# A change to a kernel

A Trainium2 kernel in raw Bass. Each change is traced through the code before it is run; then its result is given, and at the end why.

## The inputs

From the reference program:

~~~python
kernel_name = 'mk_audio_tower_d1_tok_audfeat256_r4_011a84'
~~~

The reference program's inputs, by name, type and shape:

~~~text
x: float32 [8, 375, 64]
L0_tok_l_in_w: float32 [192, 64]
L0_tok_l_in_b: float32 [192]
L0_tok_l_out_w: float32 [64, 64]
L0_tok_l_out_b: float32 [64]
L0_tok_ln1_g: float32 [64]
L0_tok_ln1_b: float32 [64]
L0_tok_ff_w1: float32 [256, 64]
L0_tok_ff_b1: float32 [256]
L0_tok_ff_w2: float32 [64, 256]
L0_tok_ff_b2: float32 [64]
L0_tok_ln2_g: float32 [64]
L0_tok_ln2_b: float32 [64]
L0_tok_m_in_w: float32 [192, 64]
L0_tok_m_in_b: float32 [192]
L0_tok_m_out_w: float32 [64, 64]
L0_tok_m_out_b: float32 [64]
L0_attn_W_Q: float32 [64, 64]
L0_attn_W_K: float32 [64, 64]
L0_attn_W_V: float32 [64, 64]
L0_ffn_Wq_pk: float32 [64, 512]
L0_ffn_pk_keys: float32 [2, 64, 8, 32]
L0_ffn_Wq: float32 [64, 512]
L0_ffn_keys_table: float32 [32768, 64]
L0_ffn_values_table: float32 [32768, 64]
L0_ffn_Wo: float32 [512, 64]
~~~

## The kernel

This version passes the check below. Parts that the changes do not touch are left out, as marked.

~~~python
from contextlib import ExitStack
import concourse.bass as bass
from concourse import mybir
import numpy as np
ALU = mybir.AluOpType
# ... lines 6 to 11 stand in the diff
NPAIR = B // 2
KSIZE = 32
LOUT = L - KSIZE + 1
# ... lines 15 to 18 left out
H = 8
DH = D // H
# ... lines 21 to 23 left out
NT = len(TT)
DFF = 4 * D
NKEY = 64
TOPK = 16
DKEY = 32
NCH = NKEY * NKEY // 128
NCAND = 100
NEG = -3.0e38
FAR = -30000.0
# ... lines 33 to 35 left out
for _n, _w in (("dft", XCH * 2 * NF), ("pe", S), ("eye", 128), ("mean", 128), ("batch_head", 2 * H), ("rot", 128),
# ... lines 37 to 50 left out
def audio_tower(nc, consts, xrows, xcols, weights, biases, pkw, wq, wo, tables, out):
    with ExitStack() as ctx:
        def sb(name, shape, dt=F32):
            return ctx.enter_context(nc.sbuf_tensor(name, shape, dt))
        ps = ctx.enter_context(nc.psum_tensor("ps", [128, 8, 512], F32))
# ... lines 56 to 61 left out
        def const(name):
            return cst[:, CONST[name][0]:CONST[name][1]]
# ... lines 64 to 70 left out
def token_mixer(nc, ps, hT, const, weight, bias, epst, cst, wts, bia, consts, xrows, xcols, weights, biases):
    with ExitStack() as ctx:
        def sb(name, shape, dt=F32):
            return ctx.enter_context(nc.sbuf_tensor(name, shape, dt))
        def sem(name):
            return ctx.enter_context(nc.semaphore(name))
# ... lines 77 to 111 left out
        s_const, s_dft, s_sel, s_x, s_xT, s_w = sem("s_const"), sem("s_dft"), sem("s_sel"), sem("s_x"), sem("s_xT"), sem("s_w")
        dft_done, sq_done, power_done, amp_done = sem("dft_done"), sem("sq_done"), sem("power_done"), sem("amp_done")
        last_done, src_done = sem("last_done"), sem("src_done")
        qk_mm, v_mm, q_ready, k_ready, v_ready = sem("qk_mm"), sem("v_mm"), sem("q_ready"), sem("k_ready"), sem("v_ready")
        qz_ready, score_done, max_done, ebias_done = sem("qz_ready"), sem("score_done"), sem("max_done"), sem("ebias_done")
        exp_done, ptr_done, pt0_ready, pt1_ready = sem("exp_done"), sem("ptr_done"), sem("pt0_ready"), sem("pt1_ready")
        rz_ready, pn_ready, pv_done, oT_ready = sem("rz_ready"), sem("pn_ready"), sem("pv_done"), sem("oT_ready")
        proj_mm, res_done = sem("proj_mm"), sem("res_done")
        mean_mm, cen_done, sqr_done, var_mm, rstd_done, norm_done, gain_done, ln_done = (
            sem("mean_mm"), sem("cen_done"), sem("sqr_done"), sem("var_mm"), sem("rstd_done"), sem("norm_done"),
            sem("gain_done"), sem("ln_done"))
        ff1_mm, relu_done, ff2_mm = sem("ff1_mm"), sem("relu_done"), sem("ff2_mm")
        kv2_mm, q2_mm, kv2_ready, q2_ready, q2z_ready = sem("kv2_mm"), sem("q2_mm"), sem("kv2_ready"), sem("q2_ready"), sem("q2z_ready")
        s2_mm, soft2, p2_mm, p2T_ready, o2_mm, om_done, o2_ready, tau_mm = (
            sem("s2_mm"), sem("soft2"), sem("p2_mm"), sem("p2T_ready"), sem("o2_mm"), sem("om_done"), sem("o2_ready"), sem("tau_mm"))
        plus_done, tau_step, win_step, tsum_step, mix_done = sem("plus_done"), sem("tau_step"), sem("win_step"), sem("tsum_step"), sem("mix_done")
        zero_done, vz_zeroed, kp_ready, vz_ready, log_done = sem("zero_done"), sem("vz_zeroed"), sem("kp_ready"), sem("vz_ready"), sem("log_done")
        AHEAD = {pt0_ready: 1, pt1_ready: 1, pv_done: 1, oT_ready: 2}
# ... lines 130 to 132 left out
        with nc.Block() as block:
            @block.sync
            def _(sp_):
                for count, n in AHEAD.items():
                    sp_.sem_inc(count, n)
# ... lines 138 to 147 left out
            def _(pool):
# ... lines 149 to 154 left out
                def feed_values(par, p):
                    for kt, (k0, kn) in enumerate(QT):
                        blocks = vz[0:kn, par, kt, :].rearrange("p (h x) -> p h x", h=H)
                        for b2 in range(2):
# ... lines 159 to 161 left out
                            nc.gpsimd.tensor_copy(blocks[:, :, c0:c0 + DH], v.rearrange("p (h d) -> p h d", h=H)).then_inc(vz_ready, 1)
# ... lines 163 to 183 left out
            def _(pe):
                def layer_norm(k, x, ready, n_ready, n):
                    for g in range(2):
                        pe.wait_ge(ready, n_ready + g)
                        nc.tensor.matmul(ps[:, g, 0:2 * S], const("mean"), x[:, two[g], :], start=True, stop=True).then_inc(mean_mm, 1)
                    for g in range(2):
                        pe.wait_ge(sqr_done, 2 * k + g + 1)
                        nc.tensor.matmul(ps[:, 2 + g, 0:2 * S], const("mean"), sqr[:, two[g], :], start=True, stop=True).then_inc(var_mm, 1)
# ... lines 192 to 229 left out
                def values(k, par, t):
# ... lines 231 to 234 left out
                    for j in range(4):
                        for kt, (k0, kn) in enumerate(QT):
                            at = 128 * (4 * hf + j) + 64 * b2
# ... lines 238 to 318 left out
            def _(act):
# ... lines 320 to 339 left out
                nc.scalar.activation(vt[0:95, :, :], ps[0:95, 0:2, :], ACT.Copy).then_inc(v_ready, 1)
                def exponentials(t):
                    hf, n = t % 2, QT[t // 4][1]
                    for j in range(4):
                        a = nc.scalar.activation(P[0:n, t % 4, j, :], ps[0:n, 2 * hf + j // 2, (j % 2) * S:(j % 2 + 1) * S],
                                                 ACT.Exp, bias=ebias[0:n, hf, j:j + 1], scale=DH ** -0.5,
                                                 accum_out=Z[0:n, t % 4, j:j + 1])
                    a.then_inc(exp_done, 1)
# ... lines 348 to 350 left out
                with act.Fori(0, NPAIR) as p:
                    def copy_turned(t):
                        act.wait_ge(ptr_done, 8 * p + t + 1)
                        nc.scalar.activation(PT[:, t % 2, 1, :], ps[0:95, 5, 0:380], ACT.Copy).then_inc(pt1_ready, 1)
# ... lines 355 to 381 left out
                for kt in range(2):
                    nc.scalar.activation(vt[0:QT[kt][1], kt, :], ps[0:QT[kt][1], kt, :], ACT.Copy).then_inc(kv2_ready, 1)
# ... lines 384 to 391 left out
            def _(dve):
                V = nc.vector
                def layer_norm(k, gain, shift):
                    for g in range(2):
                        dve.wait_ge(mean_mm, 2 * k + g + 1)
                        V.tensor_tensor(cen[:, two[g], :], x1[:, two[g], :], bank2(g), ALU.subtract).then_inc(cen_done, 1)
# ... lines 398 to 411 left out
                V.tensor_tensor(src[:, :, :], src[:, :, :], const("pe")[:, None, :].to_broadcast([128, NPAIR, S]), ALU.add).then_inc(src_done, 1)
# ... lines 413 to 416 left out
                def row_max(k, t):
                    hf, n = t % 2, QT[t // 4][1]
                    dve.wait_ge(score_done, k + 1)
                    V.tensor_reduce(negmax[0:n, hf, :].rearrange("p (b h) -> p b h", b=2),
                                    ps[0:n, 2 * hf:2 * hf + 2, 0:2 * S].rearrange("p b (h k) -> p b h k", h=2),
                                    AX.X, ALU.max, negate=True).then_inc(max_done, 1)
                    dve.wait_ge(max_done, k + 1)
                    V.tensor_scalar(ebias[0:n, hf, :], negmax[0:n, hf, :], DH ** -0.5, None, ALU.mult).then_inc(ebias_done, 1)
                def mask_queries(par, p, b2):
                    q = qT[:, p:p + 1, :] if isinstance(p, int) else qT[:, bass.ds(p, 1), :]
                    V.tensor_tensor(qz[:, par, b2, :, :], q.to_broadcast([128, H, S]),
                                    const("batch_head")[:, H * b2:H * b2 + H, None].to_broadcast([128, H, S]), ALU.mult).then_inc(qz_ready, 1)
# ... lines 429 to 433 left out
                with dve.Fori(0, NPAIR // 2) as pp:
                    for par in range(2):
                        p = pp * 2 + par
                        def copy_turned(t):
                            dve.wait_ge(ptr_done, 8 * p + t + 1)
                            V.tensor_copy(PT[:, t % 2, 0, :], ps[0:95, 4, 0:380]).then_inc(pt0_ready, 1)
# ... lines 440 to 461 left out
                V.tensor_tensor(q2z[:, :, 0:2 * H], q2[:, :, None].to_broadcast([128, NPAIR, 2 * H]),
                                const("batch_head")[:, None, :].to_broadcast([128, NPAIR, 2 * H]), ALU.mult).then_inc(q2z_ready, 1)
# ... lines 464 to 475 left out
                V.tensor_tensor(om[:, :, :], ps[:, 5, 0:2 * H * NPAIR].rearrange("p (a h) -> p a h", a=NPAIR),
                                const("batch_head")[:, None, :].to_broadcast([128, NPAIR, 2 * H]), ALU.mult).then_inc(om_done, 1)
# ... lines 478 to 486 left out
                V.scalar_tensor_tensor(sp[:, 2, :], sp[:, 1, :], 2.0, sp[:, 0, :], ALU.mult, ALU.subtract).then_inc(plus_done, 1)
# ... lines 488 to 516 left out
def retention(nc, ps, hT, x2T, epst, const, weight):
    with ExitStack() as ctx:
        def sb(name, shape, dt=F32):
            return ctx.enter_context(nc.sbuf_tensor(name, shape, dt))
        def sem(name):
            return ctx.enter_context(nc.semaphore(name))
# ... lines 523 to 525 left out
        raw = sb("r_raw", [128, 2, NPAIR, LOUT])
# ... lines 527 to 530 left out
        mean_mm, cen_done, sqr_done, var_mm, log_done, rlog_done, ln_done = (
            sem("r_mean_mm"), sem("r_cen"), sem("r_sqr"), sem("r_var_mm"), sem("r_log"), sem("r_rstd"), sem("r_ln"))
        raw_mm, raw_ready, rot_mm, cos_done, sin_done, rot_ready = (
            sem("r_raw_mm"), sem("r_raw_ready"), sem("r_rot_mm"), sem("r_cos"), sem("r_sin"), sem("r_rot"))
        v_mm, v_ready, score_mm, dec_ready, ret_mm, ret_done = (
            sem("r_v_mm"), sem("r_v_ready"), sem("r_score_mm"), sem("r_dec"), sem("r_ret_mm"), sem("r_ret"))
        def flat(a):
            return a.rearrange("p a s -> p (a s)")
        with nc.Block() as block:
            @block.tensor
            def _(pe):
                def layer_norm(k, ready, first):
                    for p in range(NPAIR):
                        if ready is not None:
                            pe.wait_ge(ready, first + 2 * p)
                        nc.tensor.matmul(ps[:, p, 0:LOUT], const("mean"), hT[:, p, :], start=True, stop=True).then_inc(mean_mm, 1)
                    for p in range(NPAIR):
                        pe.wait_ge(sqr_done, NPAIR * k + p + 1)
                        nc.tensor.matmul(ps[:, 4 + p, 0:LOUT], const("mean"), sqr[:, p, :], start=True, stop=True).then_inc(var_mm, 1)
# ... lines 550 to 568 left out
                def scores(b):
                    p, rows = b // 2, slice(64 * (b % 2), 64 * (b % 2) + 64)
# ... lines 571 to 576 left out
                    for t, (t0, n) in enumerate(TT):
                        nc.tensor.matmul(ps[0:n, 3 * (b % 2) + t, 0:LOUT - t0], rqk[rows, 1, p, t0:t0 + n],
                                         rqk[rows, 0, p, t0:LOUT], start=True, stop=True).then_inc(score_mm, 1)
# ... lines 580 to 596 left out
            def _(act):
# ... lines 598 to 608 left out
                for w in range(2):
                    for p in range(NPAIR):
                        act.wait_ge(raw_mm, NPAIR * w + p + 1)
                        nc.scalar.activation(raw[:, w, p, :], ps[:, 4 * w + p, 0:LOUT], ACT.Copy).then_inc(raw_ready, 1)
                for t, (t0, n) in enumerate(TT):
                    act.wait_ge(v_mm, t + 1)
                    nc.scalar.activation(rv[0:n, t, :], ps[0:n, t, :], ACT.Copy).then_inc(v_ready, 1)
                deviations(1)
            @block.gpsimd
            def _(pool):
                for w in range(2):
                    for p in range(NPAIR):
# ... lines 621 to 623 left out
                        nc.gpsimd.tensor_tensor(rcos[:, p, :], raw[:, w, p, :], const("cos"), ALU.mult).then_inc(cos_done, 1)
            @block.vector
            def _(dve):
                V = nc.vector
                def layer_norm(k):
                    for p in range(NPAIR):
                        dve.wait_ge(mean_mm, NPAIR * k + p + 1)
                        V.tensor_tensor(cen[:, p, :], hT[:, p, :], ps[:, p, 0:LOUT], ALU.subtract).then_inc(cen_done, 1)
# ... lines 632 to 635 left out
                for w in range(2):
                    for p in range(NPAIR):
                        dve.wait_ge(rot_mm, NPAIR * w + p + 1)
                        dve.wait_ge(cos_done, NPAIR * w + p + 1)
                        V.tensor_tensor(raw[:, w, p, :], ps[:, 4 * w + p, 0:LOUT], const("sin"), ALU.mult).then_inc(sin_done, 1)
                        dve.wait_ge(sin_done, NPAIR * w + p + 1)
                        V.tensor_tensor(rqk[:, w, p, :], raw[:, w, p, :], rcos[:, p, :], ALU.add).then_inc(rot_ready, 1)
                def decay(b):
                    for t, (t0, n) in enumerate(TT):
# ... lines 645 to 647 left out
                        V.tensor_tensor(dec[0:n, b % 2, t, 0:LOUT - t0], ps[0:n, 3 * (b % 2) + t, 0:LOUT - t0],
                                        const("decay")[0:n, 0:LOUT - t0], ALU.mult).then_inc(dec_ready, 1)
                def add(b):
                    rows = slice(64 * (b % 2), 64 * (b % 2) + 64)
                    dve.wait_ge(ret_mm, b + 1)
                    V.tensor_tensor(hT[rows, b // 2, :], hT[rows, b // 2, :], ps[rows, 6 + b % 2, 0:LOUT], ALU.add).then_inc(ret_done, 1)
# ... lines 654 to 659 left out
def product_key_attention(nc, ps, hT, x2T, const, pkw, wq, wo, tables, out):
    with ExitStack() as ctx:
        def sb(name, shape, dt=F32):
            return ctx.enter_context(nc.sbuf_tensor("k_" + name, shape, dt))
        def sem(name):
            return ctx.enter_context(nc.semaphore("k_" + name))
# ... lines 666 to 675 stand in the diff
        eyeb = sb("eyeb", [128, 128], BF16)
        causb = sb("causb", [128, 128], BF16)
        y = sb("y", [128, B, NT, D])
# ... lines 679 to 688 left out
        zs = sb("zs", [128, NT])
        gain = sb("gain", [128, 2, NT])
        aS = sb("aS", [128, NT, 2, 2, 32])
# ... lines 692 to 697 stand in the diff
        qT = sb("qT", [128, 2, LOUT])
        P = sb("P", [128, NT, LOUT])
        nmax = sb("nmax", [128, NT])
# ... lines 701 to 708 stand in the diff
            sem("xs_ready"), sem("sim_mm"), sem("sim_ready"), sem("top_step"), sem("thr_ready"), sem("ecs_ready"),
            sem("z_done"), sem("rz_z"), sem("gain_ready"))
        a_step, low_step, high_ready, low_ready, x_mm, x_ready = (
            sem("a_step"), sem("low_step"), sem("high_ready"), sem("low_ready"), sem("x_mm"), sem("x_ready"))
        log_mm, e_done, w_done, main_done = sem("log_mm"), sem("e_done"), sem("w_done"), sem("main_done")
        gains_mm, gains_ready, kv_ready, vw_mm, vw_ready, q_mm, qT_ready = (
            sem("gains_mm"), sem("gains_ready"), sem("kv_ready"), sem("vw_mm"), sem("vw_ready"), sem("q_mm"), sem("qT_ready"))
        s_mm, nmax_done, p_done, rz_ready, pn_ready, pt_mm, pt_ready, pt1_ready = (
# ... lines 717 to 723 stand in the diff
            eng.wait_ge(s, value)
            eng.sem_inc(passed, 1)
        def score_area(t, pj):
            return ((4 + pj, 0), (4 + pj, 128), (MID1, 0))[t]
        def rounds(eng, body):
            with eng.Fori(0, H // 2) as hh:
                for slot in range(2):
                    body.head(hh, slot)
                    with eng.Fori(0, NPAIR) as pair:
                        for par in range(2):
                            g = hh * 8 + pair + 4 * slot
                            i = hh * 16 + pair * 2 + (8 * slot + par)
                            body.item(i, slot, par, g, pair)
        with nc.Block() as block:
            @block.sync
            def _(sync):
# ... lines 740 to 761 stand in the diff
                eye = const("eye")
                def similarities(n, par, head):
                    wait_alone(pe, xs_ready, n + 1)
                    for t, (t0, m) in enumerate(TT):
                        rhs = (wf[:, head, :, :] if isinstance(head, int) else wf[:, bass.ds(head, 1), :, :].rearrange("p a b k -> p (a b) k"))
                        mm = mm_(ps[0:m, MID0, 128 * t:128 * t + 128], xs[:, par, t0:t0 + m], rhs, start=True, stop=True)
                    mm.then_inc(sim_mm, 1)
                def turn_scores(n, r):
                    if r == 0:
                        pe.wait_ge(low_ready, n + 1)
                    else:
                        pe.wait_ge(x_ready, 2 * n + 1)
                    bank = ps[:, MID0, :].bitcast(F16)
                    for k in range(2):
                        for t, (t0, m) in enumerate(TT):
                            mm = tr_(bank[:, LOUT * k + t0:LOUT * k + t0 + m],
                                     spl[0:m, t, 2 * r + k:2 * r + k + 2, :, :].rearrange("p b x j -> p (b x j)"), eye16[0:m, 0:m])
                    mm.then_inc(x_mm, 1)
                def log_weights(i, par, d):
                    for k in range(2):
                        c = 2 * d + k
                        mm = mm_(ps[:, 2 * (d % 2) + k, 0:LOUT], sel[:, (c // 8) % 2, c % 8, :], X[:, par, c // 8, :], start=True, stop=True)
                    mm.then_inc(log_mm, 1)
# ... lines 785 to 791 stand in the diff
                    pe.wait_ge(gain_ready, i + ahead(gain_ready))
                    for t, (t0, m) in enumerate(TT):
                        mm = tr_(ps[:, MID1, t0:t0 + m], gain[0:m, pj, t:t + 1].to_broadcast([m, 128]), eye[0:m, 0:m])
                    mm.then_inc(gains_mm, 1)
                def queries(i, slot, par, pj):
                    wait_alone(pe, kv_ready, i + 1)
                    mm_(ps[64:128, 4 + pj, 0:LOUT], wqh[:, slot, :], xs[:, par, :], start=True, stop=True).then_inc(q_mm, 1)
                def project_values(i, head):
                    wait_alone(pe, kv_ready, i + 1)
                    rhs = wos[:, head, :] if isinstance(head, int) else wos[:, bass.ds(head, 1), :].rearrange("p a d -> p (a d)")
                    for t, (t0, m) in enumerate(TT):
                        mm = mm_(ps[0:m, MID1, 64 * t:64 * t + 64], kv[0:64, t0:t0 + m], rhs, start=True, stop=True)
                    mm.then_inc(vw_mm, 1)
                def attention_scores(i, pj, last=False):
# ... lines 806 to 808 left out
                    for t, (t0, m) in enumerate(TT):
                        keys = t0 + m
                        bank, c0 = score_area(t, pj)
                        mm_(ps[0:m, bank, c0:c0 + keys], qT[64:128, pj, t0:t0 + m], kv[64:128, 0:keys], start=True, stop=False)
                        mm = mm_(ps[0:m, bank, c0 + t0:c0 + keys], eyeb[0:m, 0:m], causb[0:m, 0:m], start=False, stop=True)
# ... lines 814 to 822 left out
                def attention_output(i):
                    pe.wait_ge(pt_ready, i + 1)
                    pe.wait_ge(pt1_ready, i + 1)
                    for t, (t0, m) in enumerate(TT):
                        for kt, (k0, kn) in enumerate(TT[:t + 1]):
                            mm = mm_(ps[0:m, MID1, 64 * t:64 * t + 64], PT[0:kn, kt, t0 - k0:t0 - k0 + m], vw[0:kn, kt, :],
                                     start=(kt == 0), stop=(kt == t))
# ... lines 830 to 842 stand in the diff
                    for p in range(NPAIR):
                        mm = tr_(ps[0:m, (0, 1, 4)[t], 128 * p:128 * p + 128], hT[:, p, t0:t0 + m], eye)
# ... lines 845 to 848 left out
                turn_scores(0, 0)
                turn_scores(0, 1)
# ... lines 851 to 876 stand in the diff
                            if d == 4:
                                queries(i, slot, par, nj)
                                project_values(i, g // 4 if par else ((g + 31) // 4) % 8)
# ... lines 880 to 893 stand in the diff
                n = H * B
                spread_gains(n, 1)
                project_values(n, H - 1)
# ... lines 897 to 900 left out
            def _(act):
                A = nc.scalar.activation
                def copy_similarities(n):
                    act.wait_ge(sim_mm, n + 1)
                    A(sS[:, 0:2, :, :], ps[:, MID0, 0:256], ACT.Copy)
                    A(sS[0:88, 2, :, :], ps[0:88, MID0, 256:384], ACT.Copy).then_inc(sim_ready, 1)
                def candidate_weights(n):
                    act.wait_ge(thr_ready, n * 6 + 6)
                    A(ecs[:, :, :], rc[:, :, :], ACT.Exp)
                    A(small[:, 4, :], small[:, 3, :], ACT.Exp).then_inc(ecs_ready, 1)
                def high_part(n):
                    act.wait_ge(a_step, n * 3 + 3)
                    A(spl[:, :, 0:4, 0, :], aS[:, :, :, :, :].rearrange("p t u a j -> p t (u a) j"), ACT.Copy).then_inc(high_ready, 1)
                def copy_turned(n, par, r):
# ... lines 915 to 923 stand in the diff
                def copy_projected_values(i):
                    act.wait_ge(vw_mm, i + 1)
                    A(vw[:, 0:2, :], ps[:, MID1, 0:128], ACT.Copy)
                    A(vw[0:88, 2, :], ps[0:88, MID1, 128:192], ACT.Copy).then_inc(vw_ready, 1)
                def copy_queries(i, par, pj):
                    act.wait_ge(q_mm, i + (1 + ahead(q_mm)))
                    A(qT[64:128, par, :], ps[64:128, 4 + pj, 0:LOUT], ACT.Copy, scale=D ** -0.5).then_inc(qT_ready, 1)
                def probabilities(i, pj):
                    act.wait_ge(nmax_done, i * 3 + 3)
                    for t, (t0, m) in enumerate(TT):
                        bank, c0 = score_area(t, pj)
                        a = A(P[0:m, t, 0:t0 + m], ps[0:m, bank, c0:c0 + t0 + m], ACT.Exp, bias=nmax[0:m, t:t + 1],
                              accum_out=zz[0:m, t:t + 1])
                    a.then_inc(p_done, 1)
                def copy_turned_probabilities(i):
                    act.wait_ge(pt_mm, i + 1)
                    A(PT[:, 0, :], ps[:, MID1, 0:LOUT], ACT.Copy)
                    A(PT[0:88, 2, 0:88], ps[0:88, MID1, LOUT:LOUT + 88], ACT.Copy).then_inc(pt_ready, 1)
                act.wait_ge(wf_mm, 1)
                A(wf[:, 0, :, :], ps[0:64, 0:2, 0:64], ACT.Copy).then_inc(wf_ready, 1)
                act.wait_ge(zeroed, 6)
                copy_similarities(0)
                for p in range(2):
                    act.wait_ge(wf_mm, p + 2)
                    A(wf[:, 1:H, p, :], ps[0:64, 2 + p, 64:512].rearrange("p (h k) -> p h k", h=H - 1), ACT.Copy).then_inc(wf_ready, 1)
                for t, (t0, m) in enumerate(TT):
# ... lines 950 to 957 stand in the diff
                        pass
                    @staticmethod
# ... lines 960 to 989 stand in the diff
                copy_turned_probabilities(n)
                act.wait_ge(y_done, n + 1 + ahead(y_done))
                for t, (t0, m) in enumerate(TT):
                    act.dma_start(out[:, t0:t0 + m, :].rearrange("b t d -> t b d"), y[0:m, :, t, :]).then_inc(s_out, 16)
                act.wait_ge(s_out, 16 * NT)
            @block.gpsimd
            def _(pool):
                G = nc.gpsimd
                def centre_scores(n):
                    pool.wait_ge(thr_ready, n * 6 + 6)
# ... lines 1000 to 1021 stand in the diff
                V = nc.vector
                MX, AM, LOW, DT, EDT = 0, 1, 2, 3, 4
                def take_tokens(par, pair):
                    s = x2T[64 * par:64 * par + 64, pair, :] if isinstance(pair, int) else \
                        x2T[64 * par:64 * par + 64, bass.ds(pair, 1), :].rearrange("p a s -> p (a s)")
# ... lines 1027 to 1037 left out
                def halves_drop(n):
                    wait_alone(dve, top_step, n * STEPS + 6)
                    for t, (t0, m) in enumerate(TT):
                        for p in range(2):
                            V.match_replace(rp[0:m, t, p, :], top[0:m, t, p, 0:8], sS[0:m, t, p, :], NEG).then_inc(top_step, 1)
# ... lines 1043 to 1053 left out
                def sums_drop(n):
                    wait_alone(dve, top_step, n * STEPS + 23)
                    for t in range(NT):
                        V.match_replace(rc[:, t, :], fin[:, t, 0:8], cand[:, t, :], NEG).then_inc(top_step, 1)
                def threshold(n):
# ... lines 1059 to 1062 left out
                    V.tensor_tensor(rc[:, :, :], cand[:, :, :], fin[:, :, 0:1].to_broadcast([128, NT, NCAND]), ALU.subtract).then_inc(thr_ready, 1)
                    dve.wait_ge(thr_ready, n * 6 + 1)
                    V.scalar_tensor_tensor(small[:, LOW, :], small[:, AM, :], -DELTA, fin[:, :, 15], ALU.mult, ALU.add).then_inc(thr_ready, 1)
                    dve.wait_ge(thr_ready, n * 6 + 3)
                    V.scalar_tensor_tensor(small[:, MX, :], mx, -80.0, small[:, LOW, :], ALU.add, ALU.max).then_inc(thr_ready, 1)
                    dve.wait_ge(thr_ready, n * 6 + 4)
# ... lines 1069 to 1074 stand in the diff
                        V.scalar_tensor_tensor(ecs[:, t, :], cand[:, t, :], small[:, MX, t:t + 1], ecs[:, t, :], ALU.is_ge, ALU.mult,
                                               accum_out=zs[:, t:t + 1]).then_inc(z_done, 1)
                def token_gain(n, par):
                    dve.wait_ge(z_done, n * 3 + 3)
                    V.reciprocal(zs[:, :], zs[:, :]).then_inc(rz_z, 1)
                    dve.wait_ge(rz_z, n + 1)
                    V.tensor_tensor(gain[:, par, :], small[:, EDT, :], zs[:, :], ALU.mult).then_inc(gain_ready, 1)
                def weights(i, d):
                    dve.wait_ge(e_done, i * NDC + (d + 1))
                    V.scalar_tensor_tensor(W[:, d % 4, :, :], W[:, d % 4, :, :], 1.0, W[:, d % 4, :, :],
                                           ALU.is_ge, ALU.mult).then_inc(w_done, 1)
                def scale_sums(i, pj):
                    dve.wait_ge(gains_ready, i + 1)
                    dve.wait_ge(main_done, i * NDC + ahead(main_done))
                    V.tensor_tensor(kv[:, :], ps[:, 4 + pj, 0:LOUT], gains[:, :], ALU.mult).then_inc(kv_ready, 1)
                def row_max(i, pj):
                    dve.wait_ge(s_mm, i + 1)
                    for t, (t0, m) in enumerate(TT):
                        bank, c0 = score_area(t, pj)
                        V.tensor_reduce(nmax[0:m, t:t + 1], ps[0:m, bank, c0:c0 + t0 + m], AX.X, ALU.max, negate=True).then_inc(nmax_done, 1)
                def row_sum(i):
                    dve.wait_ge(p_done, i + 1)
                    V.reciprocal(rz[:, :], zz[:, :]).then_inc(rz_ready, 1)
# ... lines 1098 to 1100 left out
                def add_output(i, b):
                    dve.wait_ge(y_mm, i + 1)
                    for t, (t0, m) in enumerate(TT):
                        o = y[0:m, b, t, :] if isinstance(b, int) else y[0:m, bass.ds(b, 1), t, :].rearrange("p a d -> p (a d)")
                        a = V.scalar_tensor_tensor(o, ps[0:m, MID1, 64 * t:64 * t + 64], rz[0:m, t:t + 1], o, ALU.mult, ALU.add)
                    a.then_inc(y_done, 1)
                def cast(o, name):
                    V.tensor_copy(o, const(name)).then_inc(cast_done, 1)
                take_tokens(0, 0)
                take_tokens(1, 0)
                V.memset(wf[:, H, :, :], 0.0).then_inc(wf_ready, 1)
# ... lines 1112 to 1124 left out
                halves_max(0, True)
                candidates(0)
                sums_max(0, False)
# ... lines 1128 to 1135 stand in the diff
                        pass
                    @staticmethod
                    def item(i, slot, par, g, pair):
                        nj = 1 - par
                        for d in range(NDC):
                            weights(i, d)
                            if d == 2:
                                halves_max(i + 1, False)
# ... lines 1144 to 1170 stand in the diff
                rounds(dve, Body)
                n = H * B
                scale_sums(n, 1)
                row_max(n, 1)
                row_sum(n)
                copy_turned_probabilities(n, 1)
                add_output(n, B - 1)
def _constants():
# ... lines 1179 to 1185 left out
    put("dft", np.concatenate([np.cos(ang), np.sin(ang)], 2).transpose(1, 0, 2))
# ... lines 1187 to 1195 left out
    put("batch_head", (p[:, None] // DH == np.arange(2 * H)[None, :]).astype(np.float32))
# ... lines 1197 to 1209 left out
    for swapped in range(2):
        for c8 in range(8):
            for part in (0, 32):
# ... lines 1213 to 1223 left out
def _arrays(i):
# ... lines 1225 to 1251 left out
    tab = np.concatenate([np.asarray(i["L0_ffn_values_table"]), np.asarray(i["L0_ffn_keys_table"])], 1)
    tab = tab.reshape(H, 2, 8, 4, 2, 32, 128)
# ... lines 1254 to 1267 left out
~~~

## The check

Each version is built for the chip and then run in the instruction-level simulator with its race detector on. The run must end, and the outputs must be finite and agree with the reference within bounds. A version can fail by a data race, a semaphore race, a deadlock, NaN or inf, wrong values, a read of memory that it has not written, or a refusal by the build. The simulator fills memory that was never written with NaN and refuses most reads of bytes that still belong to an earlier tile.

## Change 1, to the kernel above

~~~diff
--- before.py
+++ after.py
@@ -6,6 +6,7 @@
 ACT = mybir.ActivationFunctionType
 AX = mybir.AxisListType
 F32 = mybir.dt.float32
+F32R = mybir.dt.float32r
 F16 = mybir.dt.float16
 BF16 = mybir.dt.bfloat16
 B, L, D = 8, 375, 64
@@ -666,10 +667,13 @@
         NDC = NCH // 2
         WINDOW = (0, 2, 3, 1)
         MID0, MID1 = 6, 7
-        tab = sb("tab", [128, 2, NCH, 128])
+        raw = sb("raw", [128, NCH, 128])
+        tab_high = sb("tab_high", [128, 2, NCH, 128], F32R)
+        tab_low = sb("tab_low", [128, 2, NCH, 128], F32R)
         wqh = sb("wqh", [64, 2, D])
         wos = sb("wos", [64, H, D])
-        pkw_sb = sb("pkw_sb", [DKEY, 16, 128])
+        pkw_sb = sb("pkw_sb", [DKEY, H, 128])
+        pkw0 = const("dft")[0:DKEY, 0:128 * H].rearrange("p (h x) -> p h x", h=H)
         wf = sb("wf", [64, H + 1, 2, NKEY])
         sel = sb("sel", [128, 2, 8, 128], F16)
         eye16 = sb("eye16", [128, 128], F16)
@@ -692,6 +696,8 @@
         spl = sb("spl", [128, NT, 5, 2, 32], F16)
         X = sb("X", [128, 2, 4, LOUT], F16)
         W = sb("W", [128, 4, 2, LOUT])
+        W_high = sb("W_high", [128, 4, 2, LOUT], F32R)
+        W_low = sb("W_low", [128, 4, 2, LOUT], F32R)
         gains = sb("gains", [128, LOUT])
         kv = sb("kv", [128, LOUT])
         vw = sb("vw", [128, NT, D])
@@ -701,8 +707,9 @@
         zz = sb("zz", [128, NT])
         rz = sb("rz", [128, NT])
         PT = sb("PT", [128, NT, LOUT])
-        s_tab = [sem("s_tab0"), sem("s_tab1")]
-        s_load, s_out, passed = sem("s_load"), sem("s_out"), sem("passed")
+        s_tab, tab_high_ready, tab_low_ready = sem("s_tab"), sem("tab_high_ready"), sem("tab_low_ready")
+        high_done, low_done = sem("high_done"), sem("low_done")
+        s_load, s_wo, s_out, passed = sem("s_load"), sem("s_wo"), sem("s_out"), sem("passed")
         cast_done, zeroed, wf_mm, wf_ready, y_mm0, y_ready0 = (
             sem("cast_done"), sem("zeroed"), sem("wf_mm"), sem("wf_ready"), sem("y_mm0"), sem("y_ready0"))
         xs_ready, sim_mm, sim_ready, top_step, thr_ready, ecs_ready, z_done, rz_z, gain_ready = (
@@ -717,7 +724,7 @@
             sem("s_mm"), sem("nmax_done"), sem("p_done"), sem("prz_ready"), sem("pn_ready"), sem("ppt_mm"),
             sem("ppt_ready"), sem("pt1_ready"))
         y_mm, y_done = sem("y_mm"), sem("y_done")
-        AHEAD = {q_mm: 1, gain_ready: 1, main_done: 4, y_done: 1}
+        AHEAD = {q_mm: 1, gain_ready: 1, main_done: 4, low_done: 4, y_done: 1}
         def ahead(s):
             return AHEAD[s]
         def wait_alone(eng, s, value):
@@ -740,22 +747,27 @@
                 def load(slot, head):
                     if isinstance(head, int):
                         t, q = tables[head], wq[:, head, :]
-                        sync.dma_start(tab[:, slot, :, :], t).then_inc(s_tab[slot], 16)
-                        sync.dma_start(wqh[:, slot, :], q).then_inc(s_tab[slot], 16)
                     else:
-                        sync.dma_start(tab[:, slot, :, :], tables[bass.ds(head, 1)].rearrange("a p c d -> p (a c) d")).then_inc(s_tab[slot], 16)
-                        sync.dma_start(wqh[:, slot, :], wq[:, bass.ds(head, 1), :].rearrange("p a d -> p (a d)")).then_inc(s_tab[slot], 16)
+                        t = tables[bass.ds(head, 1)].rearrange("a p c d -> p (a c) d")
+                        q = wq[:, bass.ds(head, 1), :].rearrange("p a d -> p (a d)")
+                    sync.dma_start(raw[:, :, :], t).then_inc(s_tab, 16)
+                    sync.dma_start(wqh[:, slot, :], q).then_inc(s_tab, 16)
+                def load_next(head, slot):
+                    wait_alone(sync, tab_low_ready, head * 8 + 8)
+                    wait_alone(sync, q_mm, head * 8 + ahead(q_mm))
+                    load(1 - slot, head + 1)
                 for s, n in AHEAD.items():
                     sync.sem_inc(s, n)
-                sync.dma_start(pkw_sb[:, :, :].rearrange("p a b -> p (a b)"), pkw).then_inc(s_load, 16)
-                sync.dma_start(wos[:, :, :], wo).then_inc(s_load, 16)
+                sync.dma_start(const("dft")[0:DKEY, 0:128 * H], pkw[:, 0:128 * H]).then_inc(s_load, 16)
+                sync.dma_start(pkw_sb[:, :, :].rearrange("p a b -> p (a b)"), pkw[:, 128 * H:256 * H]).then_inc(s_load, 16)
                 load(0, 0)
-                load(1, 1)
+                sync.dma_start(wos[:, :, :], wo).then_inc(s_wo, 16)
                 with sync.Fori(0, H // 2 - 1) as hh:
                     for slot in range(2):
-                        wait_alone(sync, main_done, hh * (16 * NDC) + (8 * NDC * (slot + 1) + ahead(main_done)))
-                        wait_alone(sync, q_mm, hh * 16 + (8 * (slot + 1) + ahead(q_mm)))
-                        load(slot, hh * 2 + (slot + 2))
+                        load_next(hh * 2 + slot, slot)
+                load_next(H - 2, 0)
+                wait_alone(sync, s_tab, 32 * H)
+                sync.sem_inc(s_tab, 32)
             @block.tensor
             def _(pe):
                 mm_, tr_ = nc.tensor.matmul, nc.tensor.transpose
@@ -785,7 +797,12 @@
                 def table_sum(i, slot, par, d):
                     for k in range(2):
                         c = 2 * d + k
-                        mm = mm_(ps[:, 4 + par, 0:LOUT], tab[:, slot, 8 * WINDOW[c // 8] + c % 8, :], W[:, d % 4, k, :], start=(c == 0), stop=(c == NCH - 1))
+                        at = 8 * WINDOW[c // 8] + c % 8
+                        high, low = tab_high[:, slot, at, :], tab_low[:, slot, at, :]
+                        w, w_low = W_high[:, d % 4, k, :], W_low[:, d % 4, k, :]
+                        mm_(ps[:, 4 + par, 0:LOUT], high, w, start=(c == 0), stop=False)
+                        mm_(ps[:, 4 + par, 0:LOUT], high, w_low, start=False, stop=False)
+                        mm = mm_(ps[:, 4 + par, 0:LOUT], low, w, start=False, stop=(c == NCH - 1))
                     mm.then_inc(main_done, 1)
                 def spread_gains(i, pj):
                     pe.wait_ge(y_done, i + ahead(y_done))
@@ -830,13 +847,13 @@
                     mm.then_inc(y_mm, 1)
                 pe.wait_ge(s_load, 32)
                 for p in range(2):
-                    mm = mm_(ps[0:64, p, 0:64], pkw_sb[:, 8 * p, 0:64], pkw_sb[:, 8 * p, 64:128], start=True, stop=True)
+                    mm = mm_(ps[0:64, p, 0:64], (pkw0, pkw_sb)[p][:, 0, 0:64], (pkw0, pkw_sb)[p][:, 0, 64:128], start=True, stop=True)
                 mm.then_inc(wf_mm, 1)
                 pe.wait_ge(wf_ready, 2)
                 similarities(0, 0, 0)
                 for p in range(2):
                     for h in range(1, H):
-                        mm = mm_(ps[0:64, 2 + p, 64 * h:64 * h + 64], pkw_sb[:, 8 * p + h, 0:64], pkw_sb[:, 8 * p + h, 64:128], start=True, stop=True)
+                        mm = mm_(ps[0:64, 2 + p, 64 * h:64 * h + 64], (pkw0, pkw_sb)[p][:, h, 0:64], (pkw0, pkw_sb)[p][:, h, 64:128], start=True, stop=True)
                     mm.then_inc(wf_mm, 1)
                 pe.wait_ge(wf_ready, 3)
                 for t, (t0, m) in enumerate(TT):
@@ -851,26 +868,29 @@
                 pe.wait_ge(y_ready0, NT)
                 log_weights(0, 0, 0)
                 log_weights(0, 0, 1)
-                pe.wait_ge(e_done, 1)
-                log_weights(0, 0, 2)
+                for d in range(2):
+                    pe.wait_ge(e_done, d + 1)
+                    log_weights(0, 0, d + 2)
                 pe.wait_ge(x_ready, 2)
                 similarities(1, 1, 0)
+                pe.wait_ge(s_wo, 16)
                 class Body:
                     @staticmethod
                     def head(hh, slot):
-                        wait_alone(pe, s_tab[slot], hh * 32 + 32)
+                        wait_alone(pe, tab_high_ready, hh * 16 + (8 * slot + 8))
+                        wait_alone(pe, tab_low_ready, hh * 16 + (8 * slot + 8))
                     @staticmethod
                     def item(i, slot, par, g, pair):
                         nj = 1 - par
                         for d in range(NDC):
-                            pe.wait_ge(e_done, i * NDC + (d + 2))
-                            if d + 3 < NDC:
-                                log_weights(i, par, d + 3)
+                            pe.wait_ge(e_done, i * NDC + (d + 3))
+                            if d + 4 < NDC:
+                                log_weights(i, par, d + 4)
                             else:
-                                if d == NDC - 3:
+                                if d == NDC - 4:
                                     pe.wait_ge(x_ready, i * 2 + 3)
-                                log_weights(i + 1, nj, d + 3 - NDC)
-                            pe.wait_ge(w_done, i * NDC + (d + 1))
+                                log_weights(i + 1, nj, d + 4 - NDC)
+                            pe.wait_ge(low_done, i * NDC + (d + 1) + ahead(low_done))
                             table_sum(i, slot, par, d)
                             if d == 0:
                                 spread_gains(i, nj)
@@ -880,14 +900,14 @@
                             if d == 6:
                                 attention_scores(i, nj)
                             if d == 9:
+                                turn_scores(i + 1, 0)
+                            if d == 10:
                                 turn_probabilities(i, nj)
-                            if d == 10:
-                                turn_scores(i + 1, 0)
                             if d == 11:
+                                turn_scores(i + 1, 1)
+                            if d == 12:
                                 attention_output(i)
-                            if d == 12:
-                                turn_scores(i + 1, 1)
-                            if d == 14:
+                            if d == 13:
                                 pe.wait_ge(x_ready, i * 2 + 4)
                                 similarities(i + 2, par, (g + 1) // 4)
                 rounds(pe, Body)
@@ -915,9 +935,17 @@
                     act.wait_ge(x_mm, n * 2 + (r + 1))
                     A(X[:, par, 2 * r:2 * r + 2, :], ps[:, MID0, :].bitcast(F16)[:, 0:2 * LOUT], ACT.Copy).then_inc(x_ready, 1)
                 def exponentials(i, d):
-                    act.wait_ge(main_done, i * NDC + (d - 3 + ahead(main_done)))
+                    act.wait_ge(low_done, i * NDC + (d - 3 + ahead(low_done)))
                     act.wait_ge(log_mm, i * NDC + (d + 1))
                     A(W[:, d % 4, :, :], ps[:, 2 * (d % 2):2 * (d % 2) + 2, 0:LOUT], ACT.Exp).then_inc(e_done, 1)
+                def weights_high(i, d):
+                    act.wait_ge(main_done, i * NDC + (d - 3 + ahead(main_done)))
+                    act.wait_ge(w_done, i * NDC + (d + 1))
+                    A(W_high[:, d % 4, :, :], W[:, d % 4, :, :], ACT.Copy).then_inc(high_done, 1)
+                def table_high(slot, head, part):
+                    act.wait_ge(s_tab, head * 32 + 32)
+                    rows = slice(4 * part, 4 * part + 4) if isinstance(part, int) else bass.ds(part * 4, 4)
+                    A(tab_high[:, slot, rows, :], raw[:, rows, :], ACT.Copy).then_inc(tab_high_ready, 1)
                 def copy_gains(i):
                     act.wait_ge(gains_mm, i + 1)
                     A(gains[:, :], ps[:, MID1, 0:LOUT], ACT.Copy).then_inc(gains_ready, 1)
@@ -950,8 +978,12 @@
                     act.wait_ge(y_mm0, t + 1)
                     A(y[0:m, :, t, :], ps[0:m, (0, 1, 4)[t], :].rearrange("p (b d) -> p b d", b=B), ACT.Copy).then_inc(y_ready0, 1)
                 candidate_weights(0)
+                for part in range(8):
+                    table_high(0, 0, part)
                 high_part(0)
                 copy_turned(0, 0, 0)
+                exponentials(0, 0)
+                copy_turned(0, 0, 1)
                 class Body:
                     @staticmethod
                     def head(hh, slot):
@@ -960,30 +992,34 @@
                     def item(i, slot, par, g, pair):
                         nj = 1 - par
                         for d in range(NDC):
-                            exponentials(i, d)
-                            if d == 0:
-                                copy_turned(i, par, 1)
-                            if d == 2:
+                            if d + 1 < NDC:
+                                exponentials(i, d + 1)
+                            else:
+                                exponentials(i + 1, 0)
+                            weights_high(i, d)
+                            if d == 1:
                                 copy_similarities(i + 1)
                             if d == 4:
                                 copy_gains(i)
-                            if d == 7:
+                            if d == 8:
                                 copy_queries(i, par, nj)
-                            if d == 8:
                                 copy_projected_values(i)
+                            if d == 9:
+                                table_high(1 - slot, i // 8 + 1, pair * 2 + par)
                             if d == 10:
                                 candidate_weights(i + 1)
-                            if d == 11:
+                                high_part(i + 1)
+                            if d == 12:
                                 probabilities(i, nj)
-                                high_part(i + 1)
                             if d == 13:
+                                copy_turned(i + 1, nj, 0)
+                            if d == 14:
                                 copy_turned_probabilities(i)
-                            if d == 14:
-                                copy_turned(i + 1, nj, 0)
+                            if d == 15:
+                                copy_turned(i + 1, nj, 1)
                 rounds(act, Body)
                 n = H * B
-                exponentials(n, 0)
-                copy_turned(n, 0, 1)
+                exponentials(n, 1)
                 copy_gains(n)
                 copy_projected_values(n)
                 probabilities(n, 1)
@@ -1000,22 +1036,34 @@
                     for a in range(2):
                         G.tensor_tensor(aS[:, :, :, a, :], sS[:, :, a, :].rearrange("p t (u j) -> p t u j", u=2),
                                         off[:, :, a, None, None].to_broadcast([128, NT, 2, 32]), ALU.subtract).then_inc(a_step, 1)
-                    wait_alone(pool, a_step, n * 3 + 2)
-                    G.tensor_scalar(aS[:, :, :, :, :], aS[:, :, :, :, :], -NEG, FAR, ALU.min, ALU.max).then_inc(a_step, 1)
+                def low_part(n):
                     pool.wait_ge(high_ready, n + 1)
                     G.tensor_tensor(spl[:, :, 0:4, 1, :], aS[:, :, :, :, :].rearrange("p t u a j -> p t (u a) j"),
                                     spl[:, :, 0:4, 0, :], ALU.subtract).then_inc(low_step, 1)
-                    wait_alone(pool, low_step, n + 1)
-                    G.tensor_copy(spl[:, :, 4, :, :], spl[:, :, 0, :, :]).then_inc(low_ready, 1)
+                def weights_low(i, d):
+                    pool.wait_ge(high_done, i * NDC + (d + 1))
+                    G.tensor_tensor(W_low[:, d % 4, :, :], W[:, d % 4, :, :], W_high[:, d % 4, :, :].bitcast(F32), ALU.subtract).then_inc(low_done, 1)
+                def table_low(slot, head, part):
+                    pool.wait_ge(tab_high_ready, head * 8 + (part + 1))
+                    rows = bass.ds(part * 4, 4)
+                    G.tensor_tensor(tab_low[:, slot, rows, :], raw[:, rows, :], tab_high[:, slot, rows, :].bitcast(F32), ALU.subtract).then_inc(tab_low_ready, 1)
                 pool.wait_ge(zeroed, 6)
                 centre_scores(0)
+                low_part(0)
                 class Body:
                     @staticmethod
                     def head(hh, slot):
                         pass
                     @staticmethod
                     def item(i, slot, par, g, pair):
-                        centre_scores(i + 1)
+                        for d in range(NDC):
+                            weights_low(i, d)
+                            if d == 7:
+                                centre_scores(i + 1)
+                            if d == 9:
+                                low_part(i + 1)
+                            if d == 13:
+                                table_low(1 - slot, i // 8 + 1, pair * 2 + par)
                 rounds(pool, Body)
             @block.vector
             def _(dve):
@@ -1069,6 +1117,12 @@
                     V.tensor_tensor(small[:, DT, :], small[:, MX, :], mx, ALU.subtract)
                     V.tensor_copy(off[:, :, 1], top[:, :, 1, 0]).then_inc(thr_ready, 1)
                     V.tensor_tensor(off[:, :, 0], small[:, MX, :], top[:, :, 1, 0], ALU.subtract).then_inc(thr_ready, 1)
+                def clamp_scores(n):
+                    dve.wait_ge(a_step, n * 3 + 2)
+                    V.tensor_scalar(aS[:, :, :, :, :], aS[:, :, :, :, :], -NEG, FAR, ALU.min, ALU.max).then_inc(a_step, 1)
+                def repeat_block(n):
+                    dve.wait_ge(low_step, n + 1)
+                    V.tensor_copy(spl[:, :, 4, :, :], spl[:, :, 0, :, :]).then_inc(low_ready, 1)
                 def softmax_sum(n):
                     dve.wait_ge(ecs_ready, n + 1)
                     for t in range(NT):
@@ -1128,8 +1182,14 @@
                 sums_drop(0)
                 sums_max(0, True)
                 threshold(0)
+                clamp_scores(0)
                 softmax_sum(0)
                 token_gain(0, 0)
+                repeat_block(0)
+                dve.wait_ge(tab_high_ready, 8)
+                for part in range(8):
+                    rows = slice(4 * part, 4 * part + 4)
+                    V.tensor_tensor(tab_low[:, 0, rows, :], raw[:, rows, :], tab_high[:, 0, rows, :].bitcast(F32), ALU.subtract).then_inc(tab_low_ready, 1)
                 class Body:
                     @staticmethod
                     def head(hh, slot):
@@ -1144,27 +1204,29 @@
                             if d == 3:
                                 halves_drop(i + 1)
                             if d == 4:
-                                scale_sums(i, nj)
                                 halves_max(i + 1, True)
                             if d == 5:
+                                scale_sums(i, nj)
                                 candidates(i + 1)
+                            if d == 6:
                                 sums_max(i + 1, False)
-                            if d == 6:
                                 sums_drop(i + 1)
+                            if d == 7:
                                 sums_max(i + 1, True)
-                            if d == 7:
                                 threshold(i + 1)
-                            if d == 8:
+                            if d == 9:
+                                clamp_scores(i + 1)
+                            if d == 11:
+                                repeat_block(i + 1)
+                                row_max(i, nj)
+                            if d == 12:
+                                row_sum(i)
+                                softmax_sum(i + 1)
+                            if d == 13:
+                                token_gain(i + 1, nj)
                                 dve.wait_ge(q_mm, i + 1 + ahead(q_mm))
                                 take_tokens(par, (pair + 1) % 4)
-                            if d == 9:
-                                row_max(i, nj)
-                            if d == 11:
-                                row_sum(i)
-                            if d == 12:
-                                softmax_sum(i + 1)
-                                token_gain(i + 1, nj)
-                            if d == 13:
+                            if d == 14:
                                 copy_turned_probabilities(i, nj)
                             if d == 15:
                                 add_output(i, pair * 2 if par else ((pair + 3) % 4) * 2 + 1)
~~~

### Trace

**1. Diff, hunk by hunk.**
- `F32R` is named.
- `tab` becomes `raw`, `tab_high` and `tab_low`. `pkw_sb` is halved, and `pkw0` lies over `const("dft")`.
- `W_high` and `W_low` are added, four slots each.
- Semaphores: one `s_tab`, plus `tab_high_ready`, `tab_low_ready`, `high_done`, `low_done`, `s_wo`. `AHEAD` gains `low_done: 4`.
- Sync: `load_next` and a closing `sem_inc(s_tab, 32)`.
- PE: three matmuls per chunk in `table_sum`, log weights four ahead, late steps moved.
- ACT: `weights_high`, `table_high`, exponentials one ahead, steps moved.
- Pool: `low_part`, `weights_low`, `table_low`; the clamp and the block copy go to DVE as `clamp_scores` and `repeat_block`.
- DVE: those two, the first `tab_low`, steps moved.

**2. Space.** Per partition, NCH = 32. `raw` is 16384 B and each split table 32768 B, against 32768 before. `W_high` and `W_low` are 4·2·344·4 = 11008 B each. `pkw_sb` falls by 4096. Growth is 67072 B. The buffers of this stage whose shapes are printed or inferable come to about 170 KB, plus 11 KB if `hT` and `x2T` are [128, 4, 344] fp32. The Trainium skill's SBUF page gives about 208 KiB usable. The widths of `cst`, `wts`, `bia` and `epst` are left out, so the total cannot be formed; roughly 30 KB remains for these together.

**3. `pkw0`.** It needs 1024 columns of `dft`, whose width `XCH * 2 * NF` is left out. The reader waits `s_load, 32`, which covers both key loads. `dft` belongs to the mixer, an earlier block. `wos` moved to `s_wo`, and `pe.wait_ge(s_wo, 16)` precedes the loop and therefore every `project_values`.

**4. Table loads.** Head 0 brings `s_tab` to 32. ACT's eight parts wait 32, and DVE waits `tab_high_ready` 8 and makes `tab_low_ready` 8. `load_next(0, 0)` waits 8, so every read of `raw` has ended before it is overwritten. It also waits `q_mm` 0 + 1. In the middle, `load_next(3, 1)` waits 32 and `q_mm` 25: queries of items 0 to 23 are done, so head 2's `wqh[0]` is free. The last, `load_next(6, 0)`, waits 56 and loads head 7 into slot 1. Then `s_tab` 256 is awaited and 32 added, giving 288, which is what `table_high` for head 8 (8·32 + 32) asks. No two loads are in flight together, so each wait needs the full count.

**5. Two incrementers on `tab_low_ready`.** Can Pool's first increment mix with DVE's eight? Pool waits `tab_high_ready` 9; that ACT copy waits `s_tab` 64; that load waits `tab_low_ready` 8. DVE's eight come first. For `a_step`, Pool gives 2, DVE waits 2 and gives the third, and Pool's next pair waits for `high_ready`, behind count 3. Ordered as well.

**6. Rewriting a table slot.** At item 8, d 9, ACT writes `tab_high[:, 0]`, read by head 0 until item 7. `weights_high(8, 9)` has waited `main_done` 128 + 10, of which 4 are the advance, so six sums of item 8 are done. Pool's later write follows `tab_high_ready`. PE's `head` waits 8h + 8 on both. Covered.

**7. The W ring.** `exponentials(i, d)` waits `low_done` i·16 + d + 1 including 4, so Pool has read chunk d−4. `W_high` at d: PE's d−4 is done through `main_done`, and Pool's read of it through the `low_done` wait of `exponentials(i, d + 1)` just before. `W_low` inherits the PE order through `high_done`. PE's `low_done` wait i·16 + d + 1 + 4 covers W_low, and W_high through Pool's wait. At i = 0, d = 0 it needs 5, so a real Pool increment. All rows are written, since log sums fill 128 partitions.

**8. Log banks.** PE at d writes chunk d+4 into banks 2·(d%2), after `e_done` d+3, so chunk d+2 was read from the same banks. In the prologue chunks 2 and 3 wait `e_done` 1 and 2; the second comes from ACT's loop at d 0, which needs only `log_mm` 2. Chunk 8 uses X block 2: `x_ready` 2i+2 was waited in the prologue or at d 13 of the item before. Chunk 0 of the next item waits 2i+3 at d 12.

**9. Does the new schedule lock?** PE at d needs ACT's exponential of step d+1.
- PE 4 needs `kv_ready`, DVE 5, needing ACT 4's `copy_gains` and PE 0.
- PE 6's attention overwrites the query area. Its waits (806 to 808) are left out; if it needs `qT_ready` or `vw_ready` of this item, ACT 8 needs log 9 (PE 5), sum 4 and DVE 8, all available.
- PE 9 needs DVE 11, which needs Pool's `low_part` at 9, which needs ACT 10's `high_part`, which needs DVE 9's clamp, which needs Pool 7. ACT 10 asks only sum 6 and low 7.
- PE 11 needs ACT 13, needing DVE 13 and sum 9.
- PE 12 needs ACT 14 and DVE 14, needing `turn_probabilities` from PE 10.
- PE 13 needs ACT 15, whose `exponentials(i + 1, 0)` needs log chunk 0 from PE 12 and low 12.

No arrow returns to a later PE step.

**10. Probabilities.** DVE 11 gives `nmax_done`, ACT 12 uses it, DVE 12 takes `p_done` after `weights(i, 12)`. The PE wait in `turn_probabilities` is left out; with ACT 12 it needs sum 8 only, already issued.

**11. MID0 and MID1.** MID0: similarities at PE 13, copied at ACT 1, turned at PE 9, copied ACT 13, turned PE 11 after `x_ready` 2i+3, copied ACT 15, and similarities again after `x_ready` 2i+4. MID1: gains, values, scores, turned probabilities, output; gains return after `y_done`. The `kv_ready` wait stands before the values.

**12. aS and spl.** `low_part` reads DVE's clamp through `high_ready`. `repeat_block` waits `low_step`. The next `high_part` follows `copy_turned(…, 1)`, whose `x_mm` wait shows PE has read `spl`. `copy_similarities` overwrites `sS` after ACT's `a_step` wait, hence after Pool's reads.

**13. Operands and values.** Pool touches only SBUF. The F32R tiles are written by ACT, DVE and Pool as F32R and read back as F32 by `bitcast`. Both operands of each new matmul are F32R, with N = 344 inside one bank. Start is set on chunk 0's first matmul only, stop on the last. high·w + high·w_low + low·w drops only the low·low term. The Trainium skill does not state a rounding rule for float32r.

**14. The tail.** PE 15 of item 63 waits `e_done` 1026: `exponentials(63 + 1, 0)` inside the loop gives 1025, and `exponentials(n, 1)` after it gives 1026. That one asks `low_done` 1026; 1024 + 4 arrive. `wf[:, H]` is zeroed for the surplus similarities.

**15. Weighing.** No fault stands. What remains is the unseen widths of `cst`, `wts`, `bia` and `epst` and the builder's treatment of F32R. The riskiest new access is the overwrite of `raw` by the next load; `wait_alone(sync, tab_low_ready, head * 8 + 8)` closes it. The forecast is a pass.

Verdict before the run: it passes the check (chance of passing: 77 in 100).

### Result

The version passed the check.

## Why change 1 passed

A near version deadlocked:

~~~text
DeadlockException: Deadlock detected!
simulate(): machine quiescent with 20 timeline(s) still parked — deadlock:
  core 0 I-3158: parked on SemWait { wait: SyncWait { sync_type: semaphore, id: 215, ant_name: Some("k_e_done"), wait_mode: sem_ge_reg, wait_value: None, wait_reg: Some("PE_tmp_3126") }, receive_overhead_ns: 29 }
  core 0 I-4088: parked on SemWait { wait: SyncWait { sync_type: semaphore, id: 218, ant_name: Some("k_gains_mm"), wait_mode: sem_ge_imm, wait_value: Some(65), wait_reg: None }, receive_overhead_ns: 8 }
[cut]
~~~

From that version to this one:

~~~diff
--- before.py
+++ after.py
@@ -1020,4 +1020,5 @@
                 rounds(act, Body)
                 n = H * B
+                exponentials(n, 1)
                 copy_gains(n)
                 copy_projected_values(n)
~~~

The place most easily broken is the end of the lookahead. In each trip PE waits `pe.wait_ge(e_done, i * NDC + (d + 3))`; at item 63, d 15, that is 1008 + 18 = 1026. ACT gives 1 from the `exponentials(0, 0)` ahead of its loop and 16 per item from `exponentials(i, d + 1)` or `exponentials(i + 1, 0)`, so 1 + 64·16 = 1025. The tail line `exponentials(n, 1)` gives the 1026th. It can run: it asks `low_done` 1024 + 2 = 1026 of the 1028 that arrive, and `log_mm` 1026, while PE has issued 4 + 1023 = 1027 log pairs before its last wait.

The near version differs by that one line. Its message parks one instruction on `k_e_done` with a register value, through `PE_tmp_3126`; the value is not printed, and 1026 is the code's count, so the last trip is the likely place. Another is parked on `k_gains_mm` at 65, which is `copy_gains(64)` on ACT. That count comes from `spread_gains(n, 1)`, after PE's loop. So ACT waits for PE, and PE for an exponential that ACT no longer issues.

The rule, from the code and the message: a wait needs increments whose sum reaches the value it names.

The trace in hindsight. Step 14 decided it: it counted 1025 inside the loop and 1026 from the tail line, the line the near version lacks.

Three "only" claims are false. Step 8, "which needs only `log_mm` 2": `exponentials(0, 1)` also waits `low_done` 2, which the advance of 4 meets. Step 9, "ACT 10 asks only sum 6 and low 7": it also waits `w_done` for d 10, `log_mm` for chunk 11 and, in `candidate_weights`, `thr_ready`. Step 10, "it needs sum 8 only": `exponentials(i, 13)` at ACT 12 also needs log chunk 13, issued at PE 9, and `weights_high` needs DVE's weights 12. All of these come early enough, so no lock follows.

Step 2's total rested on the unseen widths of `cst`, `wts`, `bia` and `epst`, step 3 on that of `dft`; steps 9 and 10 on left-out waits. The pass settles that the build accepts the space and the F32R operands. A run on the chip is not run.

To carry over. When a change moves a producer one step ahead and its consumer's wait one count further, add prologue, loop and tail increments and compare the sum with the last trip's wait, here 1 + 1024 + 1 against 1026.
